# A change to a kernel

A Trainium2 kernel in Tile for eight cores. Each change is traced through the code before it is run; then its result is given, and at the end why.

## The inputs

From the reference program:

~~~python
kernel_name = 'mk_seq_preln_d1_jaxref_r4_3fe075'
~~~

The reference program's inputs, by name, type and shape, before any split over the cores:

~~~text
L0_attn_inputs: bfloat16 [16, 512, 256]
L0_attn_W_qkv: bfloat16 [256, 4096]
L0_attn_W_out: bfloat16 [2048, 256]
L0_ffn_U1: bfloat16 [256, 64]
L0_ffn_V1: bfloat16 [64, 1024]
L0_ffn_b1: bfloat16 [1024]
L0_ffn_U2: bfloat16 [1024, 64]
L0_ffn_V2: bfloat16 [64, 256]
L0_ffn_b2: bfloat16 [256]
~~~

## The kernel

This version passes the check below.

~~~python
import math
import numpy as np
import concourse.bass as bass
import concourse.tile as tile
from concourse import mybir
from concourse.libnrt import PhysicalAddress
from concourse.replica_groups import get_dma_mask_from_physical, logical_to_physical_core_id
FP = mybir.dt.float32
BF = mybir.dt.bfloat16
ACT = mybir.ActivationFunctionType
ALU = mybir.AluOpType
NB, S, D = 2, 512, 256
NH, NKV, HD = 32, 16, 64
NG = 8
EPS = 1e-5
def input_shard_spec():
    return {"L0_attn_inputs": (("core_a", "core_b", "hbm"), None, None)}
def _slopes():
    base = 2.0 ** (-(2.0 ** (-(math.log2(NH) - 3))))
    return (base ** np.arange(1, NH + 1, dtype=np.float32)).astype(np.float32)
def kernel(tc: tile.TileContext, ins: dict, outs: list) -> None:
    nc = tc.nc
    x_in = ins["L0_attn_inputs"]
    wqkv = ins["L0_attn_W_qkv"]
    wout = ins["L0_attn_W_out"]
    out = outs[0]
    slopes = _slopes()
    p = np.arange(128, dtype=np.float32)
    bias_np = np.zeros((128, NH * 4), np.float32)
    for h in range(NH):
        for d in range(4):
            bias_np[:, h * 4 + d] = slopes[h] * (p - 56.0 - 128.0 * d)
    bias_dr = nc.inline_tensor(bias_np, name="alibi_bias_tab")
    cst_dr = nc.inline_tensor(np.eye(128, dtype=np.float32), name="const_tab")
    from contextlib import ExitStack
    with ExitStack() as es:
        cpool = es.enter_context(tc.tile_pool(name="cpool", bufs=1))
        wpool = es.enter_context(tc.tile_pool(name="wpool", bufs=1))
        qkpool = es.enter_context(tc.tile_pool(name="qkpool", bufs=3))
        apool = es.enter_context(tc.tile_pool(name="apool", bufs=1))
        spool = es.enter_context(tc.tile_pool(name="spool", bufs=2))
        ppool = es.enter_context(tc.tile_pool(name="ppool", bufs=4))
        fpool = es.enter_context(tc.tile_pool(name="fpool", bufs=2))
        ps_sc = es.enter_context(tc.tile_pool(name="ps_sc", bufs=2, space=bass.MemoryType.PSUM))
        ps_r = es.enter_context(tc.tile_pool(name="ps_r", bufs=4, space=bass.MemoryType.PSUM))
        x_sb = cpool.tile([128, 8, D], BF, name="x_sb")
        for b in range(2):
            nc.sync.dma_start(out=x_sb[:, b * 4 : b * 4 + 4, :], in_=x_in[b, :, :].rearrange("(t p) d -> p t d", p=128))
        ident = cpool.tile([128, 128], BF, name="ident")
        nc.gpsimd.dma_start(out=ident[:], in_=cst_dr[:, :])
        btab = cpool.tile([128, NH * 4], FP, name="btab")
        nc.gpsimd.dma_start(out=btab[:], in_=bias_dr[:, :])
        nhalf = cpool.tile([128, 8], FP, name="nhalf")
        nc.gpsimd.memset(nhalf[:], -0.5)
        wq = wpool.tile([128, 4, 2048], BF, name="wq", offset=0)
        wk = wpool.tile([128, 4, 1024], BF, name="wk", offset=16384)
        wv = wpool.tile([128, 4, 1024], BF, name="wv", offset=24576)
        def load_w(dst, n0, n1, c0, eng):
            for half in range(2):
                eng.dma_start(
                    out=dst[64 * half : 64 * half + 64, :, n0:n1],
                    in_=wqkv[:, c0 + n0 : c0 + n1].rearrange("(c p) n -> p c n", p=64),
                )
        load_w(wk, 0, 256, 2048, nc.scalar)
        load_w(wq, 0, 512, 0, nc.sync)
        load_w(wv, 0, 256, 3072, nc.scalar)
        load_w(wq, 512, 2048, 0, nc.sync)
        load_w(wk, 256, 1024, 2048, nc.sync)
        load_w(wv, 256, 1024, 3072, nc.sync)
        wo = cpool.tile([128, 24, D], BF, name="wo")
        for half in range(2):
            nc.sync.dma_start(
                out=wo[64 * half : 64 * half + 64, :, :], in_=wout[0 : 24 * HD, :].rearrange("(h p) n -> p h n", p=64)
            )
        wo2 = cpool.tile([128, 2, 2, D], BF, name="wo2")
        for gg in range(2):
            for s in range(2):
                r0 = (24 + 4 * gg + 2 * s) * HD
                nc.sync.dma_start(
                    out=wo2[64 * s : 64 * s + 64, gg, :, :], in_=wout[r0 : r0 + 2 * HD, :].rearrange("(r p) n -> p r n", p=64)
                )
        u1 = cpool.tile([128, 2, 64], BF, name="u1")
        nc.sync.dma_start(out=u1[:], in_=ins["L0_ffn_U1"][:, :].rearrange("(k p) r -> p k r", p=128))
        v1 = cpool.tile([65, 1024], BF, name="v1")
        nc.sync.dma_start(out=v1[0:64, :], in_=ins["L0_ffn_V1"][:, :])
        nc.sync.dma_start(out=v1[64:65, :], in_=ins["L0_ffn_b1"][:].rearrange("(o n) -> o n", o=1))
        u2 = cpool.tile([128, 8, 64], BF, name="u2")
        nc.sync.dma_start(out=u2[:], in_=ins["L0_ffn_U2"][:, :].rearrange("(f p) r -> p f r", p=128))
        v2 = cpool.tile([65, D], BF, name="v2")
        nc.sync.dma_start(out=v2[0:64, :], in_=ins["L0_ffn_V2"][:, :])
        nc.sync.dma_start(out=v2[64:65, :], in_=ins["L0_ffn_b2"][:].rearrange("(o n) -> o n", o=1))
        def ln(src, ntile, dst, tag):
            mv = spool.tile([128, ntile, 2], FP, name="mv_" + tag)
            for i in range(ntile):
                st = spool.tile([128, 6], FP, name="st_" + tag)
                nc.vector.bn_stats(out=st[:], in_=src(i))
                nc.vector.bn_aggr(out=mv[:, i, :], in_=st[:])
            ve = spool.tile([128, ntile], FP, name="ve_" + tag)
            nc.gpsimd.tensor_scalar(out=ve[:], in0=mv[:, :, 1], scalar1=EPS, scalar2=None, op0=ALU.add)
            rs = spool.tile([128, ntile], FP, name="rs_" + tag)
            nc.gpsimd.tensor_tensor(out=rs[:], in0=ve[:], in1=nhalf[:, 0:ntile], op=ALU.pow)
            for i in range(ntile):
                nc.vector.tensor_scalar(
                    out=dst(i), in0=src(i), scalar1=mv[:, i, 0:1], scalar2=rs[:, i : i + 1],
                    op0=ALU.subtract, op1=ALU.mult,
                )
        xn = cpool.tile([128, 8, D], BF, name="xn")
        xnT = cpool.tile([128, 4, S], BF, name="xnT")
        for b in range(2):
            ln(lambda i: x_sb[:, b * 4 + i, :], 4, lambda i: xn[:, b * 4 + i, :], "ln1")
            lo, hi = 64 * b, 64 * b + 64
            for c2 in range(2):
                pt = ps_r.tile([128, 2, S], BF, name="pt", tag="rot")
                for t in range(4):
                    for k in range(2):
                        c = 2 * c2 + k
                        nc.tensor.transpose(
                            out=pt[lo:hi, k, t * 128 : (t + 1) * 128], in_=xn[:, b * 4 + t, c * 64 : c * 64 + 64], identity=ident
                        )
                eng = nc.vector.tensor_copy if b == 0 else nc.scalar.copy
                eng(out=xnT[lo:hi, 2 * c2 : 2 * c2 + 2, :], in_=pt[lo:hi])
        qk, vt, wg = {}, {}, {}
        def reorder(g, eng):
            t = qkpool.tile([128, 4, 3, 2, 64], BF, name="wg", tag="wg", bufs=2)
            wg[g] = t
            kv = wk[64:128, :, g * 128 : (g + 1) * 128].rearrange("p c (s n) -> p c s n", n=64)
            for s in range(2):
                eng(out=t[64:128, :, 2, s, :], in_=kv[:, :, 1 - s, :])
            for s in range(2):
                w = wq[:, :, g * 256 + s * 128 : g * 256 + s * 128 + 128].rearrange("p c (r n) -> p c r n", n=64)
                eng(out=t[0:64, :, 0:2, s, :], in_=w[0:64])
                eng(out=t[64:128, :, 0:2, 1 - s, :], in_=w[64:128])
        def proj_qk(g, r):
            if g not in qk:
                qk[g] = qkpool.tile([128, 3, 2, S], BF, name="qk", tag="qk")
            pb = [ps_r.tile([128, S], FP, name="pqk%d" % i, tag="rot") for i in range(2)]
            def step(c0, c1):
                for c in range(c0, c1):
                    for hf in range(2):
                        lo, hi = 64 * hf, 64 * hf + 64
                        if r == 2 and hf == 0:
                            w = wk[lo:hi, c, g * 128 : (g + 1) * 128]
                        else:
                            w = wg[g][lo:hi, c, r, :, :].rearrange("p s n -> p (s n)")
                        nc.tensor.matmul(pb[hf][:], lhsT=w, rhs=xnT[lo:hi, c, :], start=(c == 0), stop=(c == 3))
            step(0, 2)
            yield
            step(2, 4)
            for hf in range(2):
                nc.vector.tensor_copy(out=qk[g][:, r, hf, :], in_=pb[hf][:])
            yield
        def proj_v(g):
            vt[g] = qkpool.tile([128, 2, 4, 2, 65], BF, name="vt", tag="vt", bufs=4)
            nc.gpsimd.memset(vt[g][:, :, :, :, 64:65], 1.0)
            pb = [ps_r.tile([128, 4, 128], FP, name="pv%d" % i, tag="rot") for i in range(2)]
            def step(t0, t1):
                for t in range(t0, t1):
                    for c in range(4):
                        for hf in range(2):
                            lo, hi = 64 * hf, 64 * hf + 64
                            nc.tensor.matmul(
                                pb[hf][:, t, :], lhsT=xnT[lo:hi, c, t * 128 : (t + 1) * 128],
                                rhs=wv[lo:hi, c, g * 128 : (g + 1) * 128], start=(c == 0), stop=(c == 3),
                            )
            step(0, 2)
            yield
            step(2, 4)
            for hf in range(2):
                nc.vector.tensor_copy(
                    out=vt[g][:, hf, :, :, 0:64], in_=pb[hf][:].rearrange("p t (a n) -> p t a n", n=64)
                )
            yield
        def proj(g):
            yield from proj_qk(g, 2)
            yield from proj_qk(g, 0)
            yield from proj_qk(g, 1)
            yield from proj_v(g)
        OFF = (0, 4, 7, 9)
        def diag(dst, nh):
            nc.gpsimd.affine_select(
                out=dst, in_=dst, pattern=([[0, nh]] if nh > 1 else []) + [[0, 4], [1, 128]],
                compare_op=ALU.is_ge, fill=0.0, base=0, channel_multiplier=-1,
            )
        def scores(pt, spec):
            same = spec[0][3] == spec[1][3]
            for dl in ((0,), (1,), (2, 3)):
                sc = ps_sc.tile([128, 2, S], FP, name="sc", tag="sc")
                off = 0
                spans = []
                for d in dl:
                    for j in range(4 - d):
                        for hf in range(2):
                            lo, hi = 64 * hf, 64 * hf + 64
                            g, r, sl, h = spec[hf]
                            nc.tensor.matmul(
                                sc[:, hf, off + j * 128 : off + (j + 1) * 128],
                                lhsT=qk[g][lo:hi, 2, sl, j * 128 : (j + 1) * 128],
                                rhs=qk[g][lo:hi, r, sl, (j + d) * 128 : (j + d + 1) * 128],
                                start=True, stop=True,
                            )
                    spans.append((d, off, 4 - d))
                    off += (4 - d) * 128
                for d, o, n in spans:
                    for hs in ((slice(0, 2),) if same else (slice(0, 1), slice(1, 2))):
                        h = spec[hs.start][3]
                        nc.scalar.activation(
                            out=pt[:, hs, OFF[d] : OFF[d] + n, :],
                            in_=sc[:, hs, o : o + n * 128].rearrange("p s (j q) -> p s j q", q=128),
                            func=ACT.Exp, bias=btab[:, h * 4 + d : h * 4 + d + 1], scale=0.125,
                        )
                    if d == 0:
                        diag(pt[:, :, 0:4, :], 2)
                yield
        rl = cpool.tile([128, NH, 2, 4], FP, name="rl")
        def av(pt, s, g, hh, b, odst):
            a = hh // 2
            h = 4 * g + hh
            u = ps_r.tile([128, 4, 65], FP, name="u", tag="rot")
            for i in range(4):
                for j in range(i + 1):
                    nc.tensor.matmul(
                        u[:, i, :], lhsT=pt[:, s, OFF[i - j] + j, :], rhs=vt[g][:, b, j, a, :],
                        start=(j == 0), stop=(j == i),
                    )
            nc.vector.reciprocal(out=rl[:, h, b, :], in_=u[:, :, 64])
            nc.vector.tensor_tensor(
                out=odst, in0=u[:, :, 0:64], in1=rl[:, h, b, :].unsqueeze(2).broadcast_to([128, 4, 64]), op=ALU.mult
            )
        att = apool.tile([128, 24, S], BF, name="att")
        att2 = apool.tile([128, 2, 4, S], BF, name="att2")
        yacc = cpool.tile([128, 8, D], FP, name="yacc")
        def outproj_main(tp, k):
            i0 = [b * 4 + 2 * tp for b in range(2)]
            pb = [ps_r.tile([128, 2, D], FP, name="po%d" % i, tag="rot") for i in range(2)]
            for kk in range(2):
                t = 2 * tp + kk
                for h in range(24):
                    for b in range(2):
                        lo, hi = 64 * b, 64 * b + 64
                        nc.tensor.matmul(
                            pb[b][:, kk, :], lhsT=att[lo:hi, h, t * 128 : (t + 1) * 128], rhs=wo[lo:hi, h, :],
                            start=(h == 0), stop=(h == 23),
                        )
                    if h % 8 == 7 and not (kk == 1 and h == 23):
                        yield
            for b in range(2):
                nc.vector.tensor_tensor(
                    out=yacc[:, i0[b] : i0[b] + 2, :], in0=pb[b][:], in1=x_sb[:, i0[b] : i0[b] + 2, :], op=ALU.add
                )
            yield
        def run(gen, n=1):
            for _ in range(n):
                if next(gen, "end") == "end":
                    return
        def chain(gens):
            for x in gens:
                yield from x
        reorder(0, nc.vector.tensor_copy)
        run(proj(0), 100)
        reorder(1, nc.gpsimd.tensor_copy)
        fills = chain(proj(g) for g in range(1, NG))
        done = 0
        pts = {}
        osb = {}
        def av_main(n):
            g, hh = n // 4, n % 4
            if hh == 0:
                osb[g] = spool.tile([128, 4, 4, 2, 64], BF, name="osb", tag="osb")
            for b in range(2):
                av(pts[n], b ^ (hh // 2), g, hh, b, osb[g][:, hh, :, b, :])
            if hh == 3:
                nc.sync.dma_start_transpose(
                    out=att[:, 4 * g : 4 * g + 4, :].rearrange("p h (i q) -> p (h i) q", q=128),
                    in_=osb[g][:].rearrange("p h i b d -> p (h i b d)"),
                )
        for n in range(24):
            g, hh = n // 4, n % 4
            if hh == 0 and g + 2 < NG:
                reorder(g + 2, nc.gpsimd.tensor_copy)
            a, r = hh // 2, hh % 2
            pts[n] = ppool.tile([128, 2, 10, 128], BF, name="P", tag="P")
            sc = scores(pts[n], [(g, r, a ^ hf, n) for hf in range(2)])
            for k in range(2):
                run(sc)
                want = -(-(2 * n + k + 1) * 56 // 48)
                run(fills, want - done)
                done = want
            run(sc, 2)
            if n > 0:
                av_main(n - 1)
        def av_tail(b, q):
            gg, r = q // 2, q % 2
            g = 6 + gg
            o2 = spool.tile([128, 4, 2, 64], BF, name="o2", tag="o2")
            for s in range(2):
                av(pts[(b, q)], s ^ b, g, 2 * s + r, b, o2[:, :, s, :])
            if q < 3:
                nc.sync.dma_start_transpose(
                    out=att2[:, b, q, :].rearrange("p (i q) -> p i q", q=128), in_=o2[:].rearrange("p i s d -> p (i s d)")
                )
            else:
                pt = ps_r.tile([128, S], BF, name="pto", tag="rot")
                for i in range(4):
                    nc.tensor.transpose(out=pt[:, i * 128 : (i + 1) * 128], in_=o2[:, i, :, :].rearrange("p s d -> p (s d)"), identity=ident)
                nc.vector.tensor_copy(out=att2[:, b, q, :], in_=pt[:])
        ysb = [fpool.tile([128, 4, D], BF, name="ysb%d" % b, bufs=1) for b in range(2)]
        xTs, pTs = {}, {}
        def tail_a(b):
            xn2 = fpool.tile([128, 4, D], BF, name="xn2")
            for tp in range(2):
                po = ps_r.tile([128, 2, D], FP, name="po", tag="rot")
                for kk in range(2):
                    t = 2 * tp + kk
                    for q in range(4):
                        nc.tensor.matmul(
                            po[:, kk, :], lhsT=att2[:, b, q, t * 128 : (t + 1) * 128], rhs=wo2[:, q // 2, q % 2, :],
                            start=(q == 0), stop=(q == 3),
                        )
                i0 = b * 4 + 2 * tp
                nc.vector.tensor_tensor(out=yacc[:, i0 : i0 + 2, :], in0=po[:], in1=yacc[:, i0 : i0 + 2, :], op=ALU.add)
                ln(lambda i: yacc[:, i0 + i, :], 2, lambda i: xn2[:, 2 * tp + i, :], "ln2")
                yield
            xT = fpool.tile([128, 2, S], BF, name="xT")
            pt = ps_r.tile([128, 2, 4, 128], BF, name="pt2", tag="rot")
            for k in range(2):
                for i in range(4):
                    nc.tensor.transpose(out=pt[:, k, i, :], in_=xn2[:, i, k * 128 : (k + 1) * 128], identity=ident)
            nc.vector.tensor_copy(out=xT[:], in_=pt[:].rearrange("p k i q -> p k (i q)"))
            yield
            pp = ps_r.tile([64, S], FP, name="pp", tag="rot")
            for k in range(2):
                nc.tensor.matmul(pp[:], lhsT=u1[:, k, :], rhs=xT[:, k, :], start=(k == 0), stop=(k == 1))
            pT = fpool.tile([65, S], BF, name="pT")
            nc.gpsimd.memset(pT[64:65, :], 1.0)
            nc.vector.tensor_copy(out=pT[0:64, :], in_=pp[:])
            pTs[b] = pT
            yield
        def tail_b(b):
            hT = fpool.tile([128, 8, S], BF, name="hT")
            qp = ps_r.tile([64, S], FP, name="qp", tag="rot")
            for fp in range(4):
                hp = ps_sc.tile([128, 2, S], FP, name="hp", tag="sc")
                for q in range(2):
                    f = 2 * fp + q
                    nc.tensor.matmul(hp[:, q, :], lhsT=v1[:, f * 128 : (f + 1) * 128], rhs=pTs[b][:], start=True, stop=True)
                nc.scalar.activation(out=hT[:, 2 * fp : 2 * fp + 2, :], in_=hp[:], func=ACT.Gelu_apprx_tanh)
                if fp > 0:
                    for f in range(2 * fp - 2, 2 * fp):
                        nc.tensor.matmul(qp[:], lhsT=u2[:, f, :], rhs=hT[:, f, :], start=(f == 0), stop=False)
                yield
            for f in range(6, 8):
                nc.tensor.matmul(qp[:], lhsT=u2[:, f, :], rhs=hT[:, f, :], start=False, stop=(f == 7))
            qT = fpool.tile([65, S], BF, name="qT")
            nc.gpsimd.memset(qT[64:65, :], 1.0)
            nc.vector.tensor_copy(out=qT[0:64, :], in_=qp[:])
            yield
            for tp in range(2):
                yp = ps_r.tile([128, 2, D], FP, name="yp", tag="rot")
                for k in range(2):
                    i = 2 * tp + k
                    nc.tensor.matmul(yp[:, k, :], lhsT=qT[:, i * 128 : (i + 1) * 128], rhs=v2[:], start=True, stop=True)
                i0 = b * 4 + 2 * tp
                nc.vector.tensor_tensor(out=ysb[b][:, 2 * tp : 2 * tp + 2, :], in0=yp[:], in1=yacc[:, i0 : i0 + 2, :], op=ALU.add)
            yield
        fills = chain(outproj_main(tp, 0) for tp in range(2))
        ta = tail_a(0)
        for b in range(2):
            for q in range(4):
                gg, r = q // 2, q % 2
                pts[(b, q)] = ppool.tile([128, 2, 10, 128], BF, name="P", tag="P")
                sc = scores(pts[(b, q)], [(6 + gg, r, b, 24 + 4 * gg + 2 * (hf ^ b) + r) for hf in range(2)])
                for k in range(2):
                    run(sc)
                    if b == 0:
                        if q > 0:
                            run(fills, 2)
                    elif q > 0:
                        run(ta)
                run(sc, 2)
                if b == 0 and q == 0:
                    av_main(23)
                elif q == 0:
                    av_tail(0, 3)
                else:
                    av_tail(b, q - 1)
        run(fills, 100)
        run(ta, 100)
        av_tail(1, 3)
        t0, t1 = tail_b(0), tail_a(1)
        for _ in range(4):
            run(t0)
            run(t1)
        run(t0, 100)
        run(t1, 100)
        run(tail_b(1), 100)
        land = wpool.tile([128, 2, 8, 4, D], BF, name="land", offset=0)
        with tc.collective(replica_groups=[list(range(8))], shared_outs=[land[:]], sems=2) as cc:
            for arm in tc.SwitchCoreId([mybir.EngineType.Pool, mybir.EngineType.SP], n=128):
                rank = arm.logical % 8
                root_phys = logical_to_physical_core_id(arm.logical - rank, arm.node_id_4)
                if rank == 0:
                    total = 0
                    cc.wait_entry_barrier(synchronizes=[land[:]])
                    for r in range(1, 8):
                        sp = logical_to_physical_core_id(arm.logical + r, arm.node_id_4)
                        total += bin(get_dma_mask_from_physical(sp, root_phys)).count("1")
                    for b in range(2):
                        nc.sync.dma_start(out=out[b, :, :].rearrange("(t p) d -> p t d", p=128), in_=ysb[b][:])
                        cc.wait_inc(cc.sems[b], total, acquire=[land[:, b]])
                        for r in range(1, 8):
                            nc.sync.dma_start(
                                out=out[2 * r + b, :, :].rearrange("(t p) d -> p t d", p=128), in_=land[:, b, r]
                            )
                else:
                    pa = PhysicalAddress.from_phys(root_phys, node_id=arm.node_id_4)
                    for b in range(2):
                        cc.remote_dma(
                            land[:, b, rank].rearrange("p t d -> p (t d)"), ysb[b][:].rearrange("p t d -> p (t d)"),
                            remote_sem=cc.sems[b], pid=pa.pnc, routing_id=pa.rid,
                            dma_engine_mask=get_dma_mask_from_physical(arm.pa.phys, root_phys),
                        )
~~~

## The check

Each version is built for the chip and then run in the instruction-level simulator with its race detector on. The run must end, and the outputs must be finite and agree with the reference within bounds. A version can fail by a data race, a semaphore race, a deadlock, NaN or inf, wrong values, a read of memory that it has not written, or a refusal by the build. The simulator fills memory that was never written with NaN and refuses most reads of bytes that still belong to an earlier tile. Tile gives a tile its slot at its first write; tiles of one tag take their slots in the order in which the code first writes them, while other ready work may be reordered; a deadlock over slots is found when the kernel is built. The race detector takes semaphore waits and drains, with what follows from them, as order. Queue order serves between TensorE's matmuls and transposes, except in the row-tile case below; on another engine it does not order a compute instruction's write after an earlier compute instruction's read, whatever the distance. It also counts as data races, when nothing orders them, two engines on one PSUM bank and 32-partition quadrant, reads included; two matmuls from different row tiles of one tiling mode into one bank and quadrant; and two Pool instructions in which different Q7 cores both read or both write the same 16 partitions, the cores being counted from each operand's start partition. A wait on an engine's compute instruction covers its earlier compute instructions. Most reads of SBUF or PSUM bytes last written under another tensor's name are refused, padding included.

## Change 1, to the kernel above

~~~diff
--- before.py
+++ after.py
@@ -45,13 +45,12 @@
         ps_r = es.enter_context(tc.tile_pool(name="ps_r", bufs=4, space=bass.MemoryType.PSUM))
         x_sb = cpool.tile([128, 8, D], BF, name="x_sb")
         for b in range(2):
-            nc.sync.dma_start(out=x_sb[:, b * 4 : b * 4 + 4, :], in_=x_in[b, :, :].rearrange("(t p) d -> p t d", p=128))
+            eng = (nc.sync, nc.scalar)[b]
+            eng.dma_start(out=x_sb[:, b * 4 : b * 4 + 4, :], in_=x_in[b, :, :].rearrange("(t p) d -> p t d", p=128))
         ident = cpool.tile([128, 128], BF, name="ident")
         nc.gpsimd.dma_start(out=ident[:], in_=cst_dr[:, :])
         btab = cpool.tile([128, NH * 4], FP, name="btab")
         nc.gpsimd.dma_start(out=btab[:], in_=bias_dr[:, :])
-        nhalf = cpool.tile([128, 8], FP, name="nhalf")
-        nc.gpsimd.memset(nhalf[:], -0.5)
         wq = wpool.tile([128, 4, 2048], BF, name="wq", offset=0)
         wk = wpool.tile([128, 4, 1024], BF, name="wk", offset=16384)
         wv = wpool.tile([128, 4, 1024], BF, name="wv", offset=24576)
@@ -62,9 +61,9 @@
                     in_=wqkv[:, c0 + n0 : c0 + n1].rearrange("(c p) n -> p c n", p=64),
                 )
         load_w(wk, 0, 256, 2048, nc.scalar)
-        load_w(wq, 0, 512, 0, nc.sync)
+        load_w(wq, 0, 256, 0, nc.sync)
         load_w(wv, 0, 256, 3072, nc.scalar)
-        load_w(wq, 512, 2048, 0, nc.sync)
+        load_w(wq, 256, 2048, 0, nc.sync)
         load_w(wk, 256, 1024, 2048, nc.sync)
         load_w(wv, 256, 1024, 3072, nc.sync)
         wo = cpool.tile([128, 24, D], BF, name="wo")
@@ -95,10 +94,8 @@
                 st = spool.tile([128, 6], FP, name="st_" + tag)
                 nc.vector.bn_stats(out=st[:], in_=src(i))
                 nc.vector.bn_aggr(out=mv[:, i, :], in_=st[:])
-            ve = spool.tile([128, ntile], FP, name="ve_" + tag)
-            nc.gpsimd.tensor_scalar(out=ve[:], in0=mv[:, :, 1], scalar1=EPS, scalar2=None, op0=ALU.add)
             rs = spool.tile([128, ntile], FP, name="rs_" + tag)
-            nc.gpsimd.tensor_tensor(out=rs[:], in0=ve[:], in1=nhalf[:, 0:ntile], op=ALU.pow)
+            nc.gpsimd.tensor_scalar(out=rs[:], in0=mv[:, :, 1], scalar1=EPS, scalar2=-0.5, op0=ALU.add, op1=ALU.pow)
             for i in range(ntile):
                 nc.vector.tensor_scalar(
                     out=dst(i), in0=src(i), scalar1=mv[:, i, 0:1], scalar2=rs[:, i : i + 1],
@@ -106,30 +103,29 @@
                 )
         xn = cpool.tile([128, 8, D], BF, name="xn")
         xnT = cpool.tile([128, 4, S], BF, name="xnT")
+        pt1 = [ps_r.tile([128, 2, S], BF, name="pt%d" % i, tag="rot") for i in range(2)]
         for b in range(2):
             ln(lambda i: x_sb[:, b * 4 + i, :], 4, lambda i: xn[:, b * 4 + i, :], "ln1")
             lo, hi = 64 * b, 64 * b + 64
-            for c2 in range(2):
-                pt = ps_r.tile([128, 2, S], BF, name="pt", tag="rot")
-                for t in range(4):
-                    for k in range(2):
-                        c = 2 * c2 + k
-                        nc.tensor.transpose(
-                            out=pt[lo:hi, k, t * 128 : (t + 1) * 128], in_=xn[:, b * 4 + t, c * 64 : c * 64 + 64], identity=ident
-                        )
-                eng = nc.vector.tensor_copy if b == 0 else nc.scalar.copy
-                eng(out=xnT[lo:hi, 2 * c2 : 2 * c2 + 2, :], in_=pt[lo:hi])
+            for t in range(4):
+                for c in range(4):
+                    nc.tensor.transpose(
+                        out=pt1[c // 2][lo:hi, c % 2, t * 128 : (t + 1) * 128],
+                        in_=xn[:, b * 4 + t, c * 64 : c * 64 + 64], identity=ident,
+                    )
+        nc.vector.tensor_copy(out=xnT[:, 0:2, :], in_=pt1[0][:])
+        nc.scalar.copy(out=xnT[:, 2:4, :], in_=pt1[1][:])
         qk, vt, wg = {}, {}, {}
-        def reorder(g, eng):
+        def reorder(g, lo_eng, hi_eng):
             t = qkpool.tile([128, 4, 3, 2, 64], BF, name="wg", tag="wg", bufs=2)
             wg[g] = t
             kv = wk[64:128, :, g * 128 : (g + 1) * 128].rearrange("p c (s n) -> p c s n", n=64)
             for s in range(2):
-                eng(out=t[64:128, :, 2, s, :], in_=kv[:, :, 1 - s, :])
+                hi_eng(out=t[64:128, :, 2, s, :], in_=kv[:, :, 1 - s, :])
             for s in range(2):
                 w = wq[:, :, g * 256 + s * 128 : g * 256 + s * 128 + 128].rearrange("p c (r n) -> p c r n", n=64)
-                eng(out=t[0:64, :, 0:2, s, :], in_=w[0:64])
-                eng(out=t[64:128, :, 0:2, 1 - s, :], in_=w[64:128])
+                lo_eng(out=t[0:64, :, 0:2, s, :], in_=w[0:64])
+                hi_eng(out=t[64:128, :, 0:2, 1 - s, :], in_=w[64:128])
         def proj_qk(g, r):
             if g not in qk:
                 qk[g] = qkpool.tile([128, 3, 2, S], BF, name="qk", tag="qk")
@@ -147,7 +143,8 @@
             yield
             step(2, 4)
             for hf in range(2):
-                nc.vector.tensor_copy(out=qk[g][:, r, hf, :], in_=pb[hf][:])
+                eng = nc.scalar.copy if g == 0 and hf == 1 and r != 1 else nc.vector.tensor_copy
+                eng(out=qk[g][:, r, hf, :], in_=pb[hf][:])
             yield
         def proj_v(g):
             vt[g] = qkpool.tile([128, 2, 4, 2, 65], BF, name="vt", tag="vt", bufs=4)
@@ -175,56 +172,69 @@
             yield from proj_qk(g, 0)
             yield from proj_qk(g, 1)
             yield from proj_v(g)
-        OFF = (0, 4, 7, 9)
-        def diag(dst, nh):
-            nc.gpsimd.affine_select(
-                out=dst, in_=dst, pattern=([[0, nh]] if nh > 1 else []) + [[0, 4], [1, 128]],
-                compare_op=ALU.is_ge, fill=0.0, base=0, channel_multiplier=-1,
-            )
-        def scores(pt, spec):
+        def layout(i0, i1):
+            spans, idx, o = {}, {}, 0
+            for d in range(4):
+                js = [j for j in range(4) if i0 <= j + d < i1]
+                spans[d] = (o, js)
+                for j in js:
+                    idx[(j, j + d)] = o
+                    o += 1
+            return spans, idx
+        PIECES = {"full": (0, 4, ((0,), (1,), (2, 3))), "lo": (0, 2, ((0, 1),)), "hi": (2, 4, ((0, 2), (1, 3)))}
+        def scores(pt, spec, piece):
+            i0, i1, tiles = PIECES[piece]
+            spans, _ = layout(i0, i1)
             same = spec[0][3] == spec[1][3]
-            for dl in ((0,), (1,), (2, 3)):
+            for dl in tiles:
                 sc = ps_sc.tile([128, 2, S], FP, name="sc", tag="sc")
                 off = 0
-                spans = []
+                parts = []
                 for d in dl:
-                    for j in range(4 - d):
+                    o, js = spans[d]
+                    for k, j in enumerate(js):
                         for hf in range(2):
                             lo, hi = 64 * hf, 64 * hf + 64
                             g, r, sl, h = spec[hf]
                             nc.tensor.matmul(
-                                sc[:, hf, off + j * 128 : off + (j + 1) * 128],
+                                sc[:, hf, off + k * 128 : off + (k + 1) * 128],
                                 lhsT=qk[g][lo:hi, 2, sl, j * 128 : (j + 1) * 128],
                                 rhs=qk[g][lo:hi, r, sl, (j + d) * 128 : (j + d + 1) * 128],
                                 start=True, stop=True,
                             )
-                    spans.append((d, off, 4 - d))
-                    off += (4 - d) * 128
-                for d, o, n in spans:
+                    parts.append((d, off, o, len(js)))
+                    off += len(js) * 128
+                for d, po, o, n in parts:
                     for hs in ((slice(0, 2),) if same else (slice(0, 1), slice(1, 2))):
                         h = spec[hs.start][3]
                         nc.scalar.activation(
-                            out=pt[:, hs, OFF[d] : OFF[d] + n, :],
-                            in_=sc[:, hs, o : o + n * 128].rearrange("p s (j q) -> p s j q", q=128),
+                            out=pt[:, hs, o : o + n, :],
+                            in_=sc[:, hs, po : po + n * 128].rearrange("p s (j q) -> p s j q", q=128),
                             func=ACT.Exp, bias=btab[:, h * 4 + d : h * 4 + d + 1], scale=0.125,
                         )
                     if d == 0:
-                        diag(pt[:, :, 0:4, :], 2)
+                        nc.gpsimd.affine_select(
+                            out=pt[:, :, o : o + n, :], in_=pt[:, :, o : o + n, :], pattern=[[0, 2], [0, n], [1, 128]],
+                            compare_op=ALU.is_ge, fill=0.0, base=0, channel_multiplier=-1,
+                        )
                 yield
         rl = cpool.tile([128, NH, 2, 4], FP, name="rl")
-        def av(pt, s, g, hh, b, odst):
+        def av(pt, s, g, hh, b, odst, piece):
             a = hh // 2
             h = 4 * g + hh
-            u = ps_r.tile([128, 4, 65], FP, name="u", tag="rot")
-            for i in range(4):
+            i0, i1, _ = PIECES[piece]
+            ni = i1 - i0
+            _, idx = layout(i0, i1)
+            u = ps_r.tile([128, ni, 65], FP, name="u", tag="rot")
+            for i in range(i0, i1):
                 for j in range(i + 1):
                     nc.tensor.matmul(
-                        u[:, i, :], lhsT=pt[:, s, OFF[i - j] + j, :], rhs=vt[g][:, b, j, a, :],
+                        u[:, i - i0, :], lhsT=pt[:, s, idx[(j, i)], :], rhs=vt[g][:, b, j, a, :],
                         start=(j == 0), stop=(j == i),
                     )
-            nc.vector.reciprocal(out=rl[:, h, b, :], in_=u[:, :, 64])
+            nc.vector.reciprocal(out=rl[:, h, b, i0:i1], in_=u[:, :, 64])
             nc.vector.tensor_tensor(
-                out=odst, in0=u[:, :, 0:64], in1=rl[:, h, b, :].unsqueeze(2).broadcast_to([128, 4, 64]), op=ALU.mult
+                out=odst, in0=u[:, :, 0:64], in1=rl[:, h, b, i0:i1].unsqueeze(2).broadcast_to([128, ni, 64]), op=ALU.mult
             )
         att = apool.tile([128, 24, S], BF, name="att")
         att2 = apool.tile([128, 2, 4, S], BF, name="att2")
@@ -255,10 +265,12 @@
         def chain(gens):
             for x in gens:
                 yield from x
-        reorder(0, nc.vector.tensor_copy)
-        run(proj(0), 100)
-        reorder(1, nc.gpsimd.tensor_copy)
-        fills = chain(proj(g) for g in range(1, NG))
+        reorder(0, nc.gpsimd.tensor_copy, nc.scalar.copy)
+        run(proj_qk(0, 2), 100)
+        run(proj_qk(0, 0), 100)
+        reorder(1, nc.gpsimd.tensor_copy, nc.gpsimd.tensor_copy)
+        fills = chain([proj_qk(0, 1), proj_v(0)] + [proj(g) for g in range(1, NG)])
+        nfill = 4 + 8 * (NG - 1)
         done = 0
         pts = {}
         osb = {}
@@ -267,7 +279,7 @@
             if hh == 0:
                 osb[g] = spool.tile([128, 4, 4, 2, 64], BF, name="osb", tag="osb")
             for b in range(2):
-                av(pts[n], b ^ (hh // 2), g, hh, b, osb[g][:, hh, :, b, :])
+                av(pts[n], b ^ (hh // 2), g, hh, b, osb[g][:, hh, :, b, :], "full")
             if hh == 3:
                 nc.sync.dma_start_transpose(
                     out=att[:, 4 * g : 4 * g + 4, :].rearrange("p h (i q) -> p (h i) q", q=128),
@@ -276,146 +288,169 @@
         for n in range(24):
             g, hh = n // 4, n % 4
             if hh == 0 and g + 2 < NG:
-                reorder(g + 2, nc.gpsimd.tensor_copy)
+                reorder(g + 2, nc.gpsimd.tensor_copy, nc.gpsimd.tensor_copy)
             a, r = hh // 2, hh % 2
             pts[n] = ppool.tile([128, 2, 10, 128], BF, name="P", tag="P")
-            sc = scores(pts[n], [(g, r, a ^ hf, n) for hf in range(2)])
+            sc = scores(pts[n], [(g, r, a ^ hf, n) for hf in range(2)], "full")
             for k in range(2):
                 run(sc)
-                want = -(-(2 * n + k + 1) * 56 // 48)
+                want = -(-(2 * n + k + 1) * nfill // 48)
                 run(fills, want - done)
                 done = want
             run(sc, 2)
             if n > 0:
                 av_main(n - 1)
-        def av_tail(b, q):
+        TOK = {0: (0, 0, 4), 1: (1, 0, 2), 2: (1, 2, 4)}
+        NAME = {0: "full", 1: "lo", 2: "hi"}
+        def scores_tail(pc, q):
+            b = TOK[pc][0]
             gg, r = q // 2, q % 2
-            g = 6 + gg
-            o2 = spool.tile([128, 4, 2, 64], BF, name="o2", tag="o2")
+            pts[(pc, q)] = ppool.tile([128, 2, 10, 128], BF, name="P", tag="P")
+            return scores(
+                pts[(pc, q)], [(6 + gg, r, b, 24 + 4 * gg + 2 * (hf ^ b) + r) for hf in range(2)], NAME[pc]
+            )
+        def av_tail(pc, q):
+            b, i0, i1 = TOK[pc]
+            ni = i1 - i0
+            gg, r = q // 2, q % 2
+            o2 = spool.tile([128, ni, 2, 64], BF, name="o2", tag="o2_%d" % ni)
             for s in range(2):
-                av(pts[(b, q)], s ^ b, g, 2 * s + r, b, o2[:, :, s, :])
+                av(pts[(pc, q)], s ^ b, 6 + gg, 2 * s + r, b, o2[:, :, s, :], NAME[pc])
+            dst = att2[:, b, q, i0 * 128 : i1 * 128]
             if q < 3:
                 nc.sync.dma_start_transpose(
-                    out=att2[:, b, q, :].rearrange("p (i q) -> p i q", q=128), in_=o2[:].rearrange("p i s d -> p (i s d)")
+                    out=dst.rearrange("p (i q) -> p i q", q=128), in_=o2[:].rearrange("p i s d -> p (i s d)")
                 )
             else:
-                pt = ps_r.tile([128, S], BF, name="pto", tag="rot")
-                for i in range(4):
-                    nc.tensor.transpose(out=pt[:, i * 128 : (i + 1) * 128], in_=o2[:, i, :, :].rearrange("p s d -> p (s d)"), identity=ident)
-                nc.vector.tensor_copy(out=att2[:, b, q, :], in_=pt[:])
-        ysb = [fpool.tile([128, 4, D], BF, name="ysb%d" % b, bufs=1) for b in range(2)]
-        xTs, pTs = {}, {}
-        def tail_a(b):
-            xn2 = fpool.tile([128, 4, D], BF, name="xn2")
-            for tp in range(2):
+                pt = ps_r.tile([128, ni * 128], BF, name="pto", tag="rot")
+                for i in range(ni):
+                    nc.tensor.transpose(
+                        out=pt[:, i * 128 : (i + 1) * 128], in_=o2[:, i, :, :].rearrange("p s d -> p (s d)"), identity=ident
+                    )
+                nc.vector.tensor_copy(out=dst, in_=pt[:])
+        ysb = [fpool.tile([128, TOK[pc][2] - TOK[pc][1], D], BF, name="ysb%d" % pc, bufs=1) for pc in range(3)]
+        pTs = {}
+        def tail_a(pc):
+            b, t0, t1 = TOK[pc]
+            nt = t1 - t0
+            xn2 = fpool.tile([128, nt, D], BF, name="xn2", tag="xn2_%d" % nt)
+            for tp in range(nt // 2):
                 po = ps_r.tile([128, 2, D], FP, name="po", tag="rot")
                 for kk in range(2):
-                    t = 2 * tp + kk
+                    t = t0 + 2 * tp + kk
                     for q in range(4):
                         nc.tensor.matmul(
                             po[:, kk, :], lhsT=att2[:, b, q, t * 128 : (t + 1) * 128], rhs=wo2[:, q // 2, q % 2, :],
                             start=(q == 0), stop=(q == 3),
                         )
-                i0 = b * 4 + 2 * tp
+                i0 = b * 4 + t0 + 2 * tp
                 nc.vector.tensor_tensor(out=yacc[:, i0 : i0 + 2, :], in0=po[:], in1=yacc[:, i0 : i0 + 2, :], op=ALU.add)
                 ln(lambda i: yacc[:, i0 + i, :], 2, lambda i: xn2[:, 2 * tp + i, :], "ln2")
                 yield
-            xT = fpool.tile([128, 2, S], BF, name="xT")
-            pt = ps_r.tile([128, 2, 4, 128], BF, name="pt2", tag="rot")
-            for k in range(2):
-                for i in range(4):
+            xT = fpool.tile([128, 2, nt * 128], BF, name="xT", tag="xT%d" % nt)
+            pt = ps_r.tile([128, 2, nt, 128], BF, name="pt2", tag="rot")
+            for i in range(nt):
+                for k in range(2):
                     nc.tensor.transpose(out=pt[:, k, i, :], in_=xn2[:, i, k * 128 : (k + 1) * 128], identity=ident)
             nc.vector.tensor_copy(out=xT[:], in_=pt[:].rearrange("p k i q -> p k (i q)"))
             yield
-            pp = ps_r.tile([64, S], FP, name="pp", tag="rot")
+            pp = ps_r.tile([64, nt * 128], FP, name="pp", tag="rot")
             for k in range(2):
                 nc.tensor.matmul(pp[:], lhsT=u1[:, k, :], rhs=xT[:, k, :], start=(k == 0), stop=(k == 1))
-            pT = fpool.tile([65, S], BF, name="pT")
-            nc.gpsimd.memset(pT[64:65, :], 1.0)
-            nc.vector.tensor_copy(out=pT[0:64, :], in_=pp[:])
-            pTs[b] = pT
-            yield
-        def tail_b(b):
-            hT = fpool.tile([128, 8, S], BF, name="hT")
-            qp = ps_r.tile([64, S], FP, name="qp", tag="rot")
-            for fp in range(4):
-                hp = ps_sc.tile([128, 2, S], FP, name="hp", tag="sc")
-                for q in range(2):
-                    f = 2 * fp + q
-                    nc.tensor.matmul(hp[:, q, :], lhsT=v1[:, f * 128 : (f + 1) * 128], rhs=pTs[b][:], start=True, stop=True)
-                nc.scalar.activation(out=hT[:, 2 * fp : 2 * fp + 2, :], in_=hp[:], func=ACT.Gelu_apprx_tanh)
-                if fp > 0:
-                    for f in range(2 * fp - 2, 2 * fp):
-                        nc.tensor.matmul(qp[:], lhsT=u2[:, f, :], rhs=hT[:, f, :], start=(f == 0), stop=False)
+            nc.vector.tensor_copy(out=pTs[pc][0:64, :], in_=pp[:])
+            yield
+        for pc in range(3):
+            nt = TOK[pc][2] - TOK[pc][1]
+            pTs[pc] = fpool.tile([65, nt * 128], BF, name="pT%d" % pc, bufs=1)
+            nc.gpsimd.memset(pTs[pc][64:65, :], 1.0)
+        qTs = {}
+        for pc in range(3):
+            nt = TOK[pc][2] - TOK[pc][1]
+            qTs[pc] = fpool.tile([65, nt * 128], BF, name="qT%d" % pc, bufs=1)
+            nc.gpsimd.memset(qTs[pc][64:65, :], 1.0)
+        def tail_b(pc):
+            b, t0, t1 = TOK[pc]
+            n = (t1 - t0) * 128
+            nf = 1024 // n
+            hT = fpool.tile([128, 8, n], BF, name="hT", tag="hT%d" % n)
+            for fp in range(8 // nf):
+                hp = ps_sc.tile([128, nf, n], FP, name="hp", tag="sc")
+                for q in range(nf):
+                    f = nf * fp + q
+                    nc.tensor.matmul(hp[:, q, :], lhsT=v1[:, f * 128 : (f + 1) * 128], rhs=pTs[pc][:], start=True, stop=True)
+                nc.scalar.activation(out=hT[:, nf * fp : nf * fp + nf, :], in_=hp[:], func=ACT.Gelu_apprx_tanh)
                 yield
-            for f in range(6, 8):
-                nc.tensor.matmul(qp[:], lhsT=u2[:, f, :], rhs=hT[:, f, :], start=False, stop=(f == 7))
-            qT = fpool.tile([65, S], BF, name="qT")
-            nc.gpsimd.memset(qT[64:65, :], 1.0)
-            nc.vector.tensor_copy(out=qT[0:64, :], in_=qp[:])
-            yield
-            for tp in range(2):
+            qp = ps_r.tile([64, n], FP, name="qp", tag="rot")
+            for f in range(8):
+                nc.tensor.matmul(qp[:], lhsT=u2[:, f, :], rhs=hT[:, f, :], start=(f == 0), stop=(f == 7))
+            nc.vector.tensor_copy(out=qTs[pc][0:64, :], in_=qp[:])
+            yield
+            for tp in range((t1 - t0) // 2):
                 yp = ps_r.tile([128, 2, D], FP, name="yp", tag="rot")
                 for k in range(2):
                     i = 2 * tp + k
-                    nc.tensor.matmul(yp[:, k, :], lhsT=qT[:, i * 128 : (i + 1) * 128], rhs=v2[:], start=True, stop=True)
-                i0 = b * 4 + 2 * tp
-                nc.vector.tensor_tensor(out=ysb[b][:, 2 * tp : 2 * tp + 2, :], in0=yp[:], in1=yacc[:, i0 : i0 + 2, :], op=ALU.add)
-            yield
-        fills = chain(outproj_main(tp, 0) for tp in range(2))
-        ta = tail_a(0)
-        for b in range(2):
+                    nc.tensor.matmul(yp[:, k, :], lhsT=qTs[pc][:, i * 128 : (i + 1) * 128], rhs=v2[:], start=True, stop=True)
+                i0 = b * 4 + t0 + 2 * tp
+                nc.vector.tensor_tensor(
+                    out=ysb[pc][:, 2 * tp : 2 * tp + 2, :], in0=yp[:], in1=yacc[:, i0 : i0 + 2, :], op=ALU.add
+                )
+            yield
+        om = chain(outproj_main(tp, 0) for tp in range(2))
+        a0, a1, a2 = (tail_a(pc) for pc in range(3))
+        b0, b1, b2 = (tail_b(pc) for pc in range(3))
+        plan = {
+            (0, 0): [[om], []], (0, 1): [[om], [om, om]], (0, 2): [[om], [om, om]], (0, 3): [[om], [om, om]],
+            (1, 0): [[om]], (1, 1): [[om]], (1, 2): [[om]], (1, 3): [[]],
+            (2, 0): [[a0], [a0]], (2, 1): [[a1], [a0]], (2, 2): [[a0], [a1]], (2, 3): [[a1], []],
+        }
+        prev = None
+        for pc in range(3):
             for q in range(4):
-                gg, r = q // 2, q % 2
-                pts[(b, q)] = ppool.tile([128, 2, 10, 128], BF, name="P", tag="P")
-                sc = scores(pts[(b, q)], [(6 + gg, r, b, 24 + 4 * gg + 2 * (hf ^ b) + r) for hf in range(2)])
-                for k in range(2):
+                sc = scores_tail(pc, q)
+                for grp in plan[(pc, q)]:
                     run(sc)
-                    if b == 0:
-                        if q > 0:
-                            run(fills, 2)
-                    elif q > 0:
-                        run(ta)
-                run(sc, 2)
-                if b == 0 and q == 0:
+                    for x in grp:
+                        run(x)
+                run(sc, 4)
+                if prev is None:
                     av_main(23)
-                elif q == 0:
-                    av_tail(0, 3)
                 else:
-                    av_tail(b, q - 1)
-        run(fills, 100)
-        run(ta, 100)
-        av_tail(1, 3)
-        t0, t1 = tail_b(0), tail_a(1)
-        for _ in range(4):
-            run(t0)
-            run(t1)
-        run(t0, 100)
-        run(t1, 100)
-        run(tail_b(1), 100)
-        land = wpool.tile([128, 2, 8, 4, D], BF, name="land", offset=0)
-        with tc.collective(replica_groups=[list(range(8))], shared_outs=[land[:]], sems=2) as cc:
+                    av_tail(*prev)
+                prev = (pc, q)
+        run(b0, 2)
+        av_tail(2, 3)
+        for x in (a2, b0, b0, a2, b1, a2, b1, b2, b0, b2, b1, b0, b1):
+            run(x)
+        run(b2, 100)
+        for x in (om, a0, a1, a2, b0, b1):
+            run(x, 100)
+        land = [
+            wpool.tile([128, 8, TOK[pc][2] - TOK[pc][1], D], BF, name="land%d" % pc, offset=o * 16384 // 2)
+            for pc, o in ((0, 0), (1, 2), (2, 3))
+        ]
+        with tc.collective(replica_groups=[list(range(8))], shared_outs=[x[:] for x in land], sems=3) as cc:
             for arm in tc.SwitchCoreId([mybir.EngineType.Pool, mybir.EngineType.SP], n=128):
                 rank = arm.logical % 8
                 root_phys = logical_to_physical_core_id(arm.logical - rank, arm.node_id_4)
                 if rank == 0:
                     total = 0
-                    cc.wait_entry_barrier(synchronizes=[land[:]])
+                    cc.wait_entry_barrier(synchronizes=[x[:] for x in land])
                     for r in range(1, 8):
                         sp = logical_to_physical_core_id(arm.logical + r, arm.node_id_4)
                         total += bin(get_dma_mask_from_physical(sp, root_phys)).count("1")
-                    for b in range(2):
-                        nc.sync.dma_start(out=out[b, :, :].rearrange("(t p) d -> p t d", p=128), in_=ysb[b][:])
-                        cc.wait_inc(cc.sems[b], total, acquire=[land[:, b]])
+                    for pc in range(3):
+                        b, t0, t1 = TOK[pc]
+                        def dst(r):
+                            return out[2 * r + b, t0 * 128 : t1 * 128, :].rearrange("(t p) d -> p t d", p=128)
+                        nc.sync.dma_start(out=dst(0), in_=ysb[pc][:])
+                        cc.wait_inc(cc.sems[pc], total, acquire=[land[pc][:]])
                         for r in range(1, 8):
-                            nc.sync.dma_start(
-                                out=out[2 * r + b, :, :].rearrange("(t p) d -> p t d", p=128), in_=land[:, b, r]
-                            )
+                            nc.sync.dma_start(out=dst(r), in_=land[pc][:, r])
                 else:
                     pa = PhysicalAddress.from_phys(root_phys, node_id=arm.node_id_4)
-                    for b in range(2):
+                    for pc in range(3):
                         cc.remote_dma(
-                            land[:, b, rank].rearrange("p t d -> p (t d)"), ysb[b][:].rearrange("p t d -> p (t d)"),
-                            remote_sem=cc.sems[b], pid=pa.pnc, routing_id=pa.rid,
+                            land[pc][:, rank].rearrange("p t d -> p (t d)"), ysb[pc][:].rearrange("p t d -> p (t d)"),
+                            remote_sem=cc.sems[pc], pid=pa.pnc, routing_id=pa.rid,
                             dma_engine_mask=get_dma_mask_from_physical(arm.pa.phys, root_phys),
                         )
~~~

### Trace

**Step 1. The diff by hunk.**
- x_sb: the b=1 load moves to the ACT queue. `nhalf` is removed.
- wq load: split at column 256 instead of 512.
- ln: `ve` is removed; one Pool `tensor_scalar` does add, then pow.
- xnT: two PSUM tiles `pt1` (tag rot) serve both b, evacuated by one DVE and one ACT copy.
- reorder takes two engines; some g=0 copies of qk go to ACT.
- scores/av: `layout` and `PIECES` replace `OFF`.
- Main loop: proj_qk(0,1) and proj_v(0) move into fills, nfill = 60.
- Tail: three pieces; new tags o2_4, o2_2, xn2_4, xn2_2, xT4, xT2, hT512, hT256; pT0..2, qT0..2 and ysb0..2 at bufs=1.
- land: three tiles at offsets 0, 16384, 24576; sems=3.

**Step 2. Loads and ln.** wq group 0 uses columns 0..255, covered by the first load; 256..2047 by the second. `tensor_scalar(... scalar2=-0.5, op0=ALU.add, op1=ALU.pow)` computes (var+eps)^-0.5 on SBUF operands, which Pool may access. No reader of `nhalf` or `ve` remains.

**Step 3. pt1.** Each tile is 2*512*2 = 2048 B, one bank. b=0 writes partitions 0..63 and b=1 writes 64..127, so the full-width copies read only written bytes. DVE reads pt1[0] and ACT reads pt1[1], which are different banks. The transposes contract over all 128 rows, so no two row tiles share a bank.

**Step 4. Does wg deadlock?** Tag wg has 2 slots. At n=0 `reorder(g + 2, ...)` writes wg[2] and needs wg[0]'s slot, while proj_qk(0,1), a reader of wg[0], is traced later, in the first fills. Those matmuls need wg[0], xnT and two rot tiles; none depends on wg[2]. Earlier rot tiles are freed by DVE and ACT copies. Other ready work may go ahead of the waiting Pool copies, so no cycle closes. For g=1, fills done at the end of n=3 is ceil(8*60/48) = 10 = 4 + 6, exactly the last reader of wg[1], ahead of reorder(3).

**Step 5. Are qk and vt written before use?** n=0, k=0: want = ceil(1.25) = 2, so qk[0] r=1 exists before n=1. n=1, k=0: want = 4, so vt[0] is complete before `av_main(n - 1)` with n=1. n=8: done is 20, and proj(2) ends at 20. n=23 ends at 60, all groups done. Order holds throughout.

**Step 6. layout.** full: offsets 0, 4, 7, 9, as the old OFF. lo: d=0 has j=0,1 and d=1 has j=0, so 3 blocks, 384 columns. hi: offsets 0, 2, 4, 6; tile (0,2) has 4 blocks = 512 columns, tile (1,3) has 3. Row tiles hf write `sc[:, hf, ...]`, separate 2 KiB banks. In hi, i=3 needs (0,3), (1,3), (2,3), (3,3), all in idx. Nothing unwritten is read from P.

**Step 7. Tail order.** om has 12 steps: 1+3+3+3 in piece 0, then 1 and 1, finishing at (1,1). Its first step reads att heads 0..7 only; heads 20..23 arrive with av_main(23) before later steps. av_tail(0,3) is issued in iteration (1,0), before a0 at (2,0). av_tail(1,3) is issued at (2,0), before a1 at (2,1). a2 takes its three steps before the first b2. b0 has 2+2+2 = 6 steps. At most two om tiles stay open, leaving two rot slots for u, pto or others.

**Step 8. tail_b and land.** hp for n=256 is 4*256*4 = 4096 B, as the sc slot; each matmul writes 1 KiB inside a bank. Row 64 of pT and qT is memset before use. land0 covers 16384 B, land1 and land2 8192 B each, overlaying wq, wk and wv exactly. Each of three semaphores gets one remote DMA per sender, so `total` still fits. The bodies of the collective helpers are not printed.

**Step 9. Does SBUF still hold it?** Two slots per new tag in bufs=2 pools is real growth, so it is added in bytes per partition, 32 B padding included.
- cpool: 4096 + 256 + 512 + 12288 + 2048 + 256 + 2048 + 1024 + 512 + 4096 + 4096 + 1024 + 8192 = 40448.
- wpool: 32768.
- qkpool: 3*6144 + 2*3072 + 4*2080 = 32896.
- apool: 24576 + 8192 = 32768.
- spool: osb 8192, o2_4 2048, o2_2 1024, statistics 384 = 11648.
- ppool: 4*5120 = 20480.
- fpool: ysb 4096; xn2 4096 + 2048; xT 4096 + 2048; pT 2048; qT 2048; hT512 16384; hT256 8192 = 45056.

The sum is 216064 B.

**Step 10. Against the limit.** The Trainium skill's page "SBUF — State Buffer" gives 224 KiB active less 16 KiB of descriptor scratch, about 208 KiB = 212992 B. The total is 3072 B over. The version before: fpool 32768, spool 10752 (o2 2048, statistics 512), cpool 40480, which makes 202912 B and fits. The growth is mainly `tag="hT%d" % n`, which adds 8192 B; xn2_2 and xT2 add 2048 B each, o2_2 1024 B.

Could unused second slots be left out? hT512, xn2_4, xT4 and o2_2 differ: the first three get a single tile each (pc 0), and dropping their second slots would save 12288 B and fit. But same-tag tiles share `bufs` slots sized to the largest tile, and `fpool` has bufs=2 with no override on those tiles; only ysb, pT and qT carry `bufs=1`. All pools stay open in one ExitStack, so none lends space to another. Counted by bufs, the space does not close.

**Step 11. Weighing.** Ordering, slots, banks and indices trace cleanly; the wg[2] wait is the riskiest ordering and closes through independent matmuls. The one finding is space: 216064 B against 212992 B, certain at build if each tag reserves its bufs, and harmless if single-use tags reserve one slot. The forecast is a refusal by the build for lack of SBUF space.

Verdict before the run: the build refuses it (chance of passing: 36 in 100).

### Result

The version was refused by the build.

~~~text
AssertionError: tensor_scalar on nc.gpsimd: op0=add and op1=pow must each be one of bypass, add, subtract, mult, max, min, is_equal, is_gt, is_ge, is_le, is_lt, the Pool engine's TENSOR_SCALAR op set (neuron-cc: NCC_IXCG966 "Instruction engine check failed (Pool)"; a bit-vector op pair is a Vector-engine-only form there, NCC_IBIR766). not_equal and the bit-vector ops run on nc.vector.tensor_scalar; divide, pow, mod and abs_max on neither engine's tensor_scalar
~~~

## Trying a fix

The message refuses `op0=add and op1=pow` on `nc.gpsimd` `tensor_scalar`: both operations must be in the printed Pool set, which has add and lacks pow. The change folded the old pair of Pool instructions in `ln` into one, `op0=ALU.add, op1=ALU.pow` with `scalar2=-0.5`. Step 2 checked its arithmetic and memory, not this set. The first call of `ln`, for "ln1", already issues it. A move to `nc.vector.tensor_scalar` is no cure, because the message says that pow runs on neither engine's form. The version before used pow through Pool `tensor_tensor` with a tensor exponent, and passed. A repair in that form has to supply that exponent, so `nhalf` and its memset return. The sum can be written to `rs` and raised there in place, so `ve` stays removed. No other printed line uses pow; the `ln` body also serves "ln2".

~~~diff
--- before.py
+++ after.py
@@ -52,4 +52,6 @@
         btab = cpool.tile([128, NH * 4], FP, name="btab")
         nc.gpsimd.dma_start(out=btab[:], in_=bias_dr[:, :])
+        nhalf = cpool.tile([128, 8], FP, name="nhalf")
+        nc.gpsimd.memset(nhalf[:], -0.5)
         wq = wpool.tile([128, 4, 2048], BF, name="wq", offset=0)
         wk = wpool.tile([128, 4, 1024], BF, name="wk", offset=16384)
@@ -96,5 +98,6 @@
                 nc.vector.bn_aggr(out=mv[:, i, :], in_=st[:])
             rs = spool.tile([128, ntile], FP, name="rs_" + tag)
-            nc.gpsimd.tensor_scalar(out=rs[:], in0=mv[:, :, 1], scalar1=EPS, scalar2=-0.5, op0=ALU.add, op1=ALU.pow)
+            nc.gpsimd.tensor_scalar(out=rs[:], in0=mv[:, :, 1], scalar1=EPS, scalar2=None, op0=ALU.add)
+            nc.gpsimd.tensor_tensor(out=rs[:], in0=rs[:], in1=nhalf[:, 0:ntile], op=ALU.pow)
             for i in range(ntile):
                 nc.vector.tensor_scalar(
~~~

Both Pool forms stood in the passing version, and the in-place power reads and writes the same elements on the same cores, after a wait that Tile supplies. `nhalf` is full before use and covers `ntile` 4 and 2. It adds 32 B, so the count of step 9 becomes 216096 B against 212992 B. A refusal for space may therefore have been hidden behind this one; it turns on whether tags with a single tile reserve two slots. Chance of passing: 52 in 100.

The patched version was refused by the build.

~~~text
ValueError: Not enough space for pool "fpool" with 44 kb per partition, max_allocated=0 in MemoryType.SB. There was 40.8125 kb per partition left
Pool allocated at kernel.py:43
~~~

### A second try, on top of the first

The first fault is gone, and the space shortage that it hid now shows, as steps 9 and 10 counted. The message asks 44 kb for `fpool`, which is step 9's 45056 B: ysb 4096, xn2 6144, xT 6144, pT 2048, qT 2048, hT512 16384, hT256 8192. Only 40.8125 kb, or 41792 B, are left, so 3264 B are missing. A tag with one tile thus does reserve both slots. The line that sets it off is `hT = fpool.tile([128, 8, n], BF, name="hT", tag="hT%d" % n)`: hT512 belongs to pc 0 alone, yet holds 2*8192 B. A repair has to free at least 3264 B without taking a slot that is used. One slot for hT512 frees 8192 B; one for xn2_4 and xT4 together would free 4096 B in two edits. hT256 keeps two slots, since b1 and b2 interleave.

~~~diff
--- before.py
+++ after.py
@@ -376,5 +376,5 @@
             n = (t1 - t0) * 128
             nf = 1024 // n
-            hT = fpool.tile([128, 8, n], BF, name="hT", tag="hT%d" % n)
+            hT = fpool.tile([128, 8, n], BF, name="hT", tag="hT%d" % n, bufs=1 if n == 512 else 2)
             for fp in range(8 // nf):
                 hp = ps_sc.tile([128, nf, n], FP, name="hp", tag="sc")
~~~

`fpool` falls to 36864 B against 41792 B left, and it is the last SBUF pool opened. Tag hT512 has a single tile, so its one slot is never waited for and no order changes. What remains is all that the two refusals kept from running: the wait of wg[2] on readers traced later, the pieces of the tail, and three landing tiles with three semaphores. Steps 4 to 8 found these sound, so a pass is likelier than not. Chance of passing: 77 in 100.

The patched version passed the check.

The passing run confirms the whole patched version for the check; it was not run on a chip. Both faults are cured. Given up are the removal of `nhalf` and its memset, and the single-instruction form in `ln`; `ve` stays removed. The slot taken from hT512 was never used, so no overlap is lost. Tags xn2_4 and xT4 still hold an idle second slot of 2048 B each, which could be given back too.

## Why change 1 failed

The first fault is the op set. The rule comes from the build's message: each of `op0` and `op1` of a Pool `tensor_scalar` must be in the set that it lists. The lines before the change kept to it by splitting the work: `op0=ALU.add` alone in the `tensor_scalar`, and the power in a `tensor_tensor` with `nhalf` as the exponent.

The second fault is space, and the second message bears out its rule: a tag whose tiles carry no `bufs` override reserves its pool's `bufs` slots, sized to its largest tile, even when one tile alone carries the tag. A pool must fit in what the pools opened before it leave. Before the change tail_a and tail_b took same-sized tiles for both b under one tag each, so both slots of `xn2`, `xT` and `hT` served, and everything fitted. Tags split by piece size each reserve slots of their own.

On a chip. The build refuses this version, so no program exists and nothing reaches a chip.

The trace in hindsight. The forecast of a refusal for lack of SBUF space named a real fault, but not the one that the build met first. Step 2 is where that one was missed. Its "computes (var+eps)^-0.5 on SBUF operands, which Pool may access" checks the arithmetic and the memory, never the op. Step 11's "The one finding is space" leaves the op out for the same reason.

The sum of 216064 B recounts correctly, and with it the 3072 B above 212992 B. Once `pow` was out of the way, the build did refuse for space, which settles the condition that step 11 left open: single-use tags do reserve both slots. The build's own figures put the shortage at 3264 B, where the count with `nhalf` gives 3104 B, so it had 160 B less to give than step 9 and the page's round figure allow; no printed line shows where those went. The patched version counts 207904 B by the trace's method. Steps 4 to 8 recount without error, and the passing run agrees with them.

To carry over. When two Pool instructions are fused into one `tensor_scalar`, check each of `op0` and `op1` against that instruction's own op set; an op accepted in a Pool `tensor_tensor`, as `pow` is here, need not be accepted there. When a tag is split by tile size, count every new tag at its full `bufs`; where space is short, a tag with a single tile can do with one slot.
